# A change to a kernel

A Trainium2 kernel in Tile. Each change is traced through the code before it is run; then its result is given, and at the end why.

## The inputs

The reference program's inputs, by name, type and shape:

~~~text
x: float32 [16, 64, 64, 128]
L0_conv_wf0: float32 [128, 128]
L0_conv_uf0: float32 [128, 128]
L0_conv_bf0: float32 [128]
L0_conv_wf1: float32 [128, 128]
L0_conv_uf1: float32 [128, 128]
L0_conv_bf1: float32 [128]
L0_conv_wi: float32 [128, 128]
L0_conv_ui: float32 [128, 128]
L0_conv_bi: float32 [128]
L0_conv_wo: float32 [128, 128]
L0_conv_uo: float32 [128, 128]
L0_conv_bo: float32 [128]
L0_conv_wc: float32 [128, 128]
L0_conv_uc: float32 [128, 128]
L0_conv_bc: float32 [128]
L1_attn_gamma: float32 [128]
L1_attn_beta: float32 [128]
L1_attn_w_qkv: float32 [128, 384]
L1_attn_w_out: float32 [128, 128]
L1_attn_b_out: float32 [128]
L1_attn_conv_w: float32 [8, 1, 33, 1]
L1_ffn_W: float32 [128, 128]
L1_ffn_V: float32 [128, 128]
L1_ffn_gamma: float32 [128]
L1_ffn_beta: float32 [128]
~~~

## The kernel

This version passes the check below. Parts that the changes do not touch are left out, as marked.

~~~python
from contextlib import ExitStack
import concourse.bass as bass
import concourse.tile as tile
from concourse import bass_isa, mybir
from concourse.masks import make_identity
from concourse._compat import with_exitstack
F32 = mybir.dt.float32
AF = mybir.ActivationFunctionType
ALU = mybir.AluOpType
AX = mybir.AxisListType
PSUM = bass.MemoryType.PSUM
DRAM = bass.MemoryType.DRAM
P = 128
EPS = 1e-5
def inv_std(nc, pool, out, var, mhalf, tag):
    p, n = var.shape
    ve = pool.tile([P, n], F32, tag=f"{tag}_ve", name=f"{tag}_ve")
    nc.gpsimd.tensor_scalar(ve[:p], var, EPS, None, ALU.add)
    nc.gpsimd.tensor_tensor(out, ve[:p], mhalf[:p, :n], ALU.pow)
def group_stats(nc, tc, x, ident, mhalf, gmean, grstd):
    B, D0, D1, F = x.shape
    N = D0 * D1
    K = N // P
    GS = 4
    with ExitStack() as ctx:
        cp = ctx.enter_context(tc.tile_pool(name="gs_c", bufs=1))
        ld = ctx.enter_context(tc.tile_pool(name="gs_ld", bufs=3))
        sp = ctx.enter_context(tc.tile_pool(name="gs_s", bufs=2))
        ps = ctx.enter_context(tc.tile_pool(name="gs_ps", bufs=4, space=PSUM))
        ps1 = ctx.enter_context(tc.tile_pool(name="gs_ps1", bufs=1, space=PSUM))
        avg = cp.tile([P, P], F32, name="gs_avg")
# ... lines 32 to 37 left out
        mv = cp.tile([P, B, 2], F32, name="gs_mv")
        for b in range(B):
            xb = ld.tile([P, K, F], F32, tag="xb", name="gs_xb")
            nc.sync.dma_start(out=xb, in_=x[b].rearrange("i j f -> (i j) f").rearrange("(p k) f -> p k f", k=K))
            st = sp.tile([P, K // 4, 6], F32, tag="st", name="gs_st")
            for q in range(K // 4):
                tp = ps.tile([P, 4, P], F32, tag="tp", name="gs_tp")
                for k in range(4):
                    nc.tensor.transpose(tp[:, k, :], xb[:, 4 * q + k, :], ident)
                nc.vector.bn_stats(st[:, q, :], tp.rearrange("p k n -> p (k n)"))
            nc.vector.bn_aggr(mv[:, b, :], st.rearrange("p q s -> p (q s)"))
        mean = cp.tile([P, B], F32, name="gs_mean")
        nc.vector.tensor_copy(mean, mv[:, :, 0])
        mg = ps1.tile([P, B], F32, tag="mg", name="gs_mg")
        nc.tensor.matmul(mg, avg, mean, start=True, stop=True)
        nc.vector.tensor_copy(gmean, mg)
        dev = cp.tile([P, B], F32, name="gs_dev")
# ... lines 55 to 57 left out
        vg = ps1.tile([P, B], F32, tag="vg", name="gs_vg")
        nc.tensor.matmul(vg, avg, dev, start=True, stop=True)
        var = cp.tile([P, B], F32, name="gs_var")
        nc.vector.tensor_copy(var, vg)
        inv_std(nc, cp, grstd, var, mhalf, "gs")
def lstm_grid(nc, tc, x, w, u, bias, ident, mhalf, gmean, grstd, t1, acc):
    B, D0, D1, F = x.shape
    S = 2
    HB = B // S
    T = P // HB
    NC = D0 * HB
    KT = NC // P
    AHEAD = 5
    xv = x.rearrange("b i j f -> (i j) b f")
    tv = t1.rearrange("b n f -> n b f")
    with ExitStack() as ctx:
        cp = ctx.enter_context(tc.tile_pool(name="ls_c", bufs=1))
        ld = ctx.enter_context(tc.tile_pool(name="ls_ld", bufs=AHEAD + 4))
        wk = ctx.enter_context(tc.tile_pool(name="ls_wk", bufs=2))
        sm = ctx.enter_context(tc.tile_pool(name="ls_sm", bufs=4))
        ps_z = ctx.enter_context(tc.tile_pool(name="ls_psz", bufs=5, space=PSUM))
        ps_t = ctx.enter_context(tc.tile_pool(name="ls_pst", bufs=1, space=PSUM))
        wt, ut, bt = [], [], []
        for g in range(5):
            a = cp.tile([P, P], F32, name=f"ls_w{g}")
            nc.sync.dma_start(out=a, in_=w[g])
            wt.append(a)
            a = cp.tile([P, P], F32, name=f"ls_u{g}")
            nc.sync.dma_start(out=a, in_=u[g])
            ut.append(a)
            a = cp.tile([P, 1], F32, name=f"ls_b{g}")
            nc.sync.dma_start(out=a, in_=bias[g].rearrange("(p o) -> p o", o=1))
            bt.append(a)
        hs = [cp.tile([P, S, D0 + 1, HB], F32, name=f"ls_h{k}") for k in range(2)]
        cs = [cp.tile([P, S, D0 + 1, HB], F32, name=f"ls_cell{k}") for k in range(2)]
        for a in (*hs, *cs, acc):
            nc.vector.memset(a, 0.0)
        rows = [cp.tile([P, KT, 2 * F + 4], F32, name=f"ls_tt{k}") for k in range(7)]
# ... lines 96 to 99 left out
        def unit(t, d, s0, s1):
            v = Unit()
            v.t, v.d, v.s0, v.s1, v.ns = t, d, s0, s1, s1 - s0
            v.lo, v.hi = max(0, d - D1 + 1), min(d, D0 - 1) + 1
            v.n = v.hi - v.lo
            v.len = v.n * HB
# ... lines 106 to 109 left out
            whole = sum(r[2] == T for r in runs)
            v.parts = [(P, 0, whole)] if whole else []
            v.parts += [(runs[-1][2] * HB, whole, len(runs))] if whole < len(runs) else []
            def part(a, first):
                return a[:, s0:s1, first : first + v.n].rearrange("p s c b -> p s (c b)")
            hp, hn = hs[(d + 1) % 2], hs[d % 2]
            before, now = cs[(d + 1) % 2], cs[d % 2]
            v.hu, v.hl, v.ho = part(hp, v.lo), part(hp, v.lo + 1), part(hn, v.lo + 1)
            v.cu, v.cl, v.co = part(before, v.lo), part(before, v.lo + 1), part(now, v.lo + 1)
            v.tt = rows[t % len(rows)]
            v.z, v.a = {}, {}
            return v
        def view(v, a):
            return a[:, : v.cols].rearrange("p (s x) -> p s x", s=v.ns)
        def span(v, s, i, c):
            return slice((s - v.s0) * v.len + (i - v.lo) * HB, (s - v.s0) * v.len + (i - v.lo + c) * HB)
        def at(v, s, i, c):
            r = v.d + (D1 - 1) * i
            return slice(r, r + (D1 - 1) * (c - 1) + 1, D1 - 1), slice(s * HB, s * HB + HB)
        def norm(v, a):
            return a[:, v.s0 * HB : v.s1 * HB].rearrange("p (s b) -> p s b", b=HB)[:, :, None, :].to_broadcast([P, v.ns, v.n, HB])
        def load(v):
            v.xt = ld.tile([P, KT, F], F32, tag="xt", name="ls_xt")
            for k, s, i, c in v.tiles:
                nc.sync.dma_start(out=v.xt[: c * HB, k, :], in_=xv[at(v, s, i, c)])
        def enter(v):
            xp = ps_t.tile([P, NC], F32, tag="xp", name="ls_xp")
            for k, s, i, c in v.tiles:
                q = c * HB
                nc.tensor.transpose(xp[:, span(v, s, i, c)], v.xt[:q, k, :], ident[:q, :q])
            v.xn = wk.tile([P, NC], F32, tag="xn", name="ls_xn", bufs=4)[:, : v.cols]
            a = v.xn.rearrange("p (s c b) -> p s c b", s=v.ns, b=HB)
            nc.vector.tensor_tensor(
                a, xp[:, : v.cols].rearrange("p (s c b) -> p s c b", s=v.ns, b=HB), norm(v, gmean), ALU.subtract
            )
            nc.gpsimd.tensor_tensor(a, a, norm(v, grstd), ALU.mult)
        def add_states(v):
            v.hsum = view(v, wk.tile([P, NC], F32, tag="hsum", name="ls_hsum"))
            nc.vector.tensor_add(v.hsum, v.hu, v.hl)
        def gate_x(v, g):
            v.z[g] = ps_z.tile([P, NC], F32, tag="z", name="ls_z")
            nc.tensor.matmul(v.z[g][:, : v.cols], wt[g], v.xn, start=True, stop=False)
        def gate_h(v, g):
            hin = (v.hu, v.hl)[g] if g < 2 else v.hsum
            nc.tensor.matmul(view(v, v.z[g]), ut[g], hin, start=False, stop=True)
            a = wk.tile([P, NC], F32, tag=f"g{g}", name=f"ls_g{g}", bufs=3)
            nc.scalar.activation(a[:, : v.cols], v.z[g][:, : v.cols], AF.Tanh if g == 4 else AF.Sigmoid, bias=bt[g])
            v.a[g] = view(v, a)
        def turn(v):
            hq = ps_t.tile([P, KT, P], F32, tag="hq", name="ls_hq")
            for k, s, i, c in v.tiles:
                q = c * HB
                j = (i - v.lo) * HB
                nc.tensor.transpose(hq[:q, k, :], v.ho[:, s - v.s0, j : j + q], ident)
            for q, k0, k1 in v.parts:
                nc.vector.tensor_add(v.tt[:q, k0:k1, 0:F], hq[:q, k0:k1, :], v.xt[:q, k0:k1, :])
        def measure(v):
            for k, s, i, c in v.tiles:
                q = c * HB
                st = sm.tile([P, 6], F32, tag="st", name="ls_st")
                nc.vector.bn_stats(st[:q], v.tt[:q, k, 0:F])
                nc.vector.bn_aggr(v.tt[:q, k, F : F + 2], st[:q])
        def factors(v):
            k = len(v.tiles)
            mean, var = v.tt[:, 0:k, F], v.tt[:, 0:k, F + 1]
            ve = sm.tile([P, 2, KT], F32, tag="ve", name="ls_ve")
            nc.gpsimd.tensor_scalar(ve[:, 0, :k], var, EPS, None, ALU.add)
            nc.gpsimd.tensor_scalar(ve[:, 1, :k], var, 1.0 + EPS, EPS * EPS, ALU.mult, ALU.add)
            nc.gpsimd.tensor_tensor(v.tt[:, 0:k, F + 2], ve[:, 0, :k], mhalf[:, :k], ALU.pow)
            nc.gpsimd.tensor_tensor(v.tt[:, 0:k, F + 3], ve[:, 1, :k], mhalf[:, :k], ALU.pow)
            v.nb = sm.tile([P, KT], F32, tag="nb", name="ls_nb")
            nc.gpsimd.tensor_tensor(v.nb[:, :k], mean, v.tt[:, 0:k, F + 3], ALU.mult)
            nc.gpsimd.tensor_scalar(v.nb[:, :k], v.nb[:, :k], -1.0, None, ALU.mult)
        def normalise(v):
            for k, s, i, c in v.tiles:
                q = c * HB
                nc.scalar.activation(
                    v.tt[:q, k, F + 4 :], v.tt[:q, k, 0:F], AF.Identity, bias=v.nb[:q, k : k + 1],
                    scale=v.tt[:q, k, F + 3 : F + 4],
                )
        def store(v):
            for k, s, i, c in v.tiles:
                nc.sync.dma_start(out=tv[at(v, s, i, c)], in_=v.tt[: c * HB, k, :])
        def collect(v):
            yq = ps_t.tile([P, NC], F32, tag="yq", name="ls_yq")
            for k, s, i, c in v.tiles:
                q = c * HB
                nc.tensor.transpose(yq[:, span(v, s, i, c)], v.tt[:q, k, F + 4 :], ident[:q, :q])
            ar = acc[:, v.lo : v.hi, v.s0 * HB : v.s1 * HB].rearrange("p c (s b) -> p s c b", b=HB)
            nc.vector.tensor_add(ar, ar, yq[:, : v.cols].rearrange("p (s c b) -> p s c b", s=v.ns, b=HB))
        units, ready = [], {-1: []}
        for d in range(D0 + D1 - 1):
            n = min(d, D0 - 1) + 1 - max(0, d - D1 + 1)
            halves = [(0, S)] if n * B <= NC else [(s, s + 1) for s in range(S)]
            last = [v for v in units if v.d == d - 1]
            for s0, s1 in halves:
                v = unit(len(units), d, s0, s1)
                units.append(v)
                t = max([p.t for p in last if p.s0 < s1 and s0 < p.s1], default=-1)
                ready.setdefault(t, []).append(v)
        def get(t):
            return units[t] if 0 <= t < len(units) else None
        def slot(t):
            v, p1, p2, p3, p4, after, nxt = (get(t + j) for j in (0, -1, -2, -3, -4, 1, 2))
            if far := get(t + AHEAD):
                load(far)
            if v:
                for g in (0, 1, 2, 4, 3):
# ... lines 218 to 247 left out
        ):
            for t in range(AHEAD):
                load(units[t])
            for t in range(2):
                enter(units[t])
# ... lines 253 to 258 left out
def column(nc, pool, vec, name):
    a = pool.tile([P, 1], F32, name=name)
    nc.sync.dma_start(out=a, in_=vec.rearrange("(p o) -> p o", o=1))
    return a
def head_mask(nc, pool, heads):
    mask = pool.tile([P, heads], F32, name="head_mask")
    nc.gpsimd.memset(mask, 1.0)
    dh = P // heads
    for base, sign in ((0, 1), (dh - 1, -1)):
        nc.gpsimd.affine_select(
            out=mask, in_=mask, compare_op=ALU.is_ge, fill=0.0, base=base,
            pattern=[[-dh * sign, heads]], channel_multiplier=sign,
        )
    return mask
def by_head(nc, pool, src, mask, name, bufs=None):
    heads, m = mask.shape[1], src.shape[1]
    a = pool.tile([P, heads, m], F32, tag=name, name=name, bufs=bufs)
    nc.gpsimd.tensor_tensor(
        a, src[:, None, :].to_broadcast([P, heads, m]), mask[:, :, None].to_broadcast([P, heads, m]), ALU.mult
    )
    return a
def landmarks(nc, tc, acc, gamma, beta, wqkv, mask, ident, ql, kl, pinvT):
    B, M = ql.shape[1:]
    H = mask.shape[1]
    NP = H // 2
    ITERS = 6
    GI = 2
    NG = B // GI
    GROUP = 4
    halves = [slice(0, M), slice(M, P)]
    with ExitStack() as ctx:
        cp = ctx.enter_context(tc.tile_pool(name="lm_c", bufs=1))
        wk = ctx.enter_context(tc.tile_pool(name="lm_wk", bufs=GROUP))
        ps = ctx.enter_context(tc.tile_pool(name="lm_ps", bufs=8, space=PSUM))
        def bank():
            return ps.tile([P, GI * NP, M], F32, tag="bank", name="lm_bank")
        def work(tag):
            return wk.tile([P, GI * NP, M], F32, tag=tag, name=f"lm_{tag}")
        gm = cp.tile([P, 1], F32, name="lm_gm")
        nc.vector.tensor_scalar(gm, gamma, 1.0 / M, None, ALU.mult)
        xl = cp.tile([P, M, B], F32, name="lm_xl")
        nc.vector.tensor_scalar(xl, acc, gm, beta, ALU.mult, ALU.add)
        step = 512 // B
        for w, (dst, scale) in enumerate(((ql, 0.25), (kl, 1.0))):
            for i in range(0, M, step):
                p = ps.tile([P, step, B], F32, tag="bank", name="lm_bank")
                nc.tensor.matmul(p, wqkv[:, w * P : (w + 1) * P], xl[:, i : i + step, :], start=True, stop=True)
                nc.scalar.activation(dst[:, :, i : i + step].rearrange("p b i -> p i b"), p, AF.Copy, scale=scale)
        eye = cp.tile([P, M], F32, name="lm_eye")
        nc.vector.tensor_add(eye, ident[:, 0:M], ident[:, M:P])
        eyes = []
        for v in (7.0, 15.0, 13.0):
            t = cp.tile([P, GI * NP, M], F32, name=f"lm_eye{int(v)}")
            nc.vector.tensor_scalar(t, eye[:, None, :].to_broadcast([P, GI * NP, M]), v, None, ALU.mult)
            eyes.append(t)
        def each(f):
            for m in range(GI * NP):
                for r in halves:
                    f(m, r)
        def turned(a):
            p = bank()
            each(lambda m, r: nc.tensor.matmul(p[r, m, :], a[r, m, :], eye[r, :], start=True, stop=True))
            return p
        def products(lhsT, rhs):
            p = bank()
            each(lambda m, r: nc.tensor.matmul(p[r, m, :], lhsT[r, m, :], rhs[r, m, :], start=True, stop=True))
            return p
        X = cp.tile([P, NG, GI * NP, M], F32, name="lm_x")
        XT = cp.tile([P, NG, GI * NP, M], F32, name="lm_xt")
        sums = cp.tile([P, 2, NG, GI * NP], F32, name="lm_sums")
        for k in range(NG):
            s = bank()
            for g in range(GI):
                b = k * GI + g
                qm = by_head(nc, wk, ql[:, b, :], mask, "lm_qm")
                for n in range(NP):
                    nc.tensor.matmul(s[:, g * NP + n, :], qm[:, 2 * n : 2 * n + 2, :], kl[:, b, :], start=True, stop=True)
            mx = wk.tile([P, GI * NP], F32, tag="mx", name="lm_mx")
            nc.vector.tensor_reduce(mx, s, AX.X, ALU.max)
            e = work("e")
            nc.vector.tensor_tensor(e, s, mx[:, :, None].to_broadcast([P, GI * NP, M]), ALU.subtract)
            nc.scalar.activation(e, e, AF.Exp)
            nc.vector.tensor_reduce(mx, e, AX.X, ALU.add)
            nc.vector.reciprocal(mx, mx)
            nc.vector.tensor_tensor(X[:, k], e, mx[:, :, None].to_broadcast([P, GI * NP, M]), ALU.mult)
            nc.scalar.copy(XT[:, k], turned(X[:, k]))
            nc.vector.tensor_reduce(sums[:, 0, k], X[:, k], AX.X, ALU.add, apply_absolute_value=True)
            nc.vector.tensor_reduce(sums[:, 1, k], XT[:, k], AX.X, ALU.add, apply_absolute_value=True)
        top = cp.tile([P, 2], F32, name="lm_top")
        nc.vector.tensor_reduce(top, sums.rearrange("p s b n -> p s (b n)"), AX.X, ALU.max)
        nc.gpsimd.partition_all_reduce(top, top, P, bass_isa.ReduceOp.max)
        z_scale = cp.tile([P, 1], F32, name="lm_zscale")
        nc.vector.tensor_mul(z_scale, top[:, 0:1], top[:, 1:2])
        nc.vector.reciprocal(z_scale, z_scale)
        def eye_minus(i, p, tag):
            a = work(tag)
            nc.vector.scalar_tensor_tensor(
                a.rearrange("p n m -> p (n m)"), p.rearrange("p n m -> p (n m)"), -1.0,
                eyes[i].rearrange("p n m -> p (n m)"), ALU.mult, ALU.add,
            )
            return a
        for k0 in range(0, NG, GROUP):
            ks = range(k0, min(k0 + GROUP, NG))
            z, zT = {}, {}
            for k in ks:
# ... lines 364 to 366 left out
            for it in range(ITERS):
# ... lines 368 to 381 left out
                for k in ks:
                    if it + 1 < ITERS:
                        t = turned(zT[k])
                        z[k] = work("z")
                        nc.vector.tensor_copy(z[k], t)
                    else:
                        for g in range(GI):
                            nc.sync.dma_start(
                                out=pinvT[k * GI + g],
                                in_=zT[k][:, g * NP : (g + 1) * NP, :].rearrange("p n m -> p (n m)"),
                            )
def conv_bands(nc, tc, conv_w, dram, ident, bands, edges):
    H, _, KS, _ = conv_w.shape
    E = edges.shape[2]
    row = H * 3 * P
    with ExitStack() as ctx:
        sp = ctx.enter_context(tc.tile_pool(name="cb_s", bufs=1))
        ps = ctx.enter_context(tc.tile_pool(name="cb_ps", bufs=2, space=PSUM))
        flat = dram.tile([P * (row + 1)], F32, name="cb_flat")
        zero = sp.tile([P, row + 1], F32, name="cb_zero")
        nc.vector.memset(zero, 0.0)
        nc.sync.dma_start(out=flat.rearrange("(m c) -> m c", m=P), in_=zero)
        first = P - KS // 2
        nc.sync.dma_start(
            out=flat.rearrange("(m c) -> m c", m=P)[:, :row].rearrange("m (h c) -> m h c", h=H)[:, :, first : first + KS],
            in_=conv_w.rearrange("h a k c -> (a c) h k").to_broadcast([P, H, KS]),
        )
        tm = sp.tile([P, H, 3, P], F32, name="cb_tm")
        nc.sync.dma_start(out=tm.rearrange("m h s p -> m (h s p)"), in_=flat[: P * row].rearrange("(m c) -> m c", m=P))
        for h in range(H):
            t = ps.tile([P, 3, P], F32, tag="t", name="cb_t")
# ... lines 413 to 417 left out
def attention(nc, tc, t1, gamma, beta, wqkv, w_out, b_out, conv_w, ffn_w, mask, ident, mhalf, dram, ql, kl, pinvT, t2, wx, wx_stats):
    B, N, _ = t1.shape
    F = P
    H = mask.shape[1]
    M = kl.shape[2]
    DH = F // H
    K = N // P
    C = 4
    Q = K // C
    NP = H // 2
    E = W2 = 2 * DH
    GC = C * P
    BF = mybir.dt.bfloat16
    with ExitStack() as ctx:
        cp = ctx.enter_context(tc.tile_pool(name="at_c", bufs=1))
        bands = cp.tile([P, H, P], F32, name="bands")
        edges = cp.tile([P, H, E], F32, name="edges")
        conv_bands(nc, tc, conv_w, dram, ident, bands, edges)
        big = ctx.enter_context(tc.tile_pool(name="at_big", bufs=2))
        wk = ctx.enter_context(tc.tile_pool(name="at_wk", bufs=1))
        sm = ctx.enter_context(tc.tile_pool(name="at_sm", bufs=2))
        ps_q = ctx.enter_context(tc.tile_pool(name="at_psq", bufs=3, space=PSUM))
        ps_s = ctx.enter_context(tc.tile_pool(name="at_pss", bufs=2, space=PSUM))
        def twin():
            return ps_q.tile([P, 2, GC], F32, tag="twin", name="at_twin")
        def bank(shape):
            return ps_s.tile(shape, F32, tag="bank", name="at_bank")
        wo = cp.tile([P, F], F32, name="at_wo")
        nc.sync.dma_start(out=wo, in_=w_out)
        bo = cp.tile([P, F], F32, name="at_bo")
        nc.sync.dma_start(out=bo, in_=b_out.rearrange("(o f) -> o f", o=1).to_broadcast([P, F]))
        wf = cp.tile([P, P], F32, name="at_wf")
        nc.sync.dma_start(out=wf, in_=ffn_w)
        t = bank([P, C, P])
        nc.tensor.transpose(t[:, 0, :], wf, ident)
        wfT = cp.tile([P, P], F32, name="at_wfT")
        nc.vector.tensor_copy(wfT, t[:, 0, :])
        ones = cp.tile([P, W2], F32, name="at_ones")
        nc.vector.memset(ones, 1.0)
        ones_b = cp.tile([P, P], BF, name="at_onesb")
        nc.vector.memset(ones_b, 1.0)
        nth = cp.tile([P, 3], F32, name="at_nth")
        nc.vector.tensor_reduce(nth, ident.rearrange("p (n s) -> p s n", n=NP)[:, 0:3, :], AX.X, ALU.add)
        minus = cp.tile([P, 2, M], F32, name="at_minus")
        nc.vector.tensor_scalar(minus, nth[:, 0:2, None].to_broadcast([P, 2, M]), -1.0, None, ALU.mult)
        heads = cp.tile([P, 2, DH], F32, name="at_heads")
# ... lines 464 to 466 left out
        vs = [cp.tile([P, H, K, DH], F32, name=f"at_vh{k}") for k in range(2)]
        R = cp.tile([P, K, H, DH], F32, name="at_R")
        split = cp.tile([P, NP, W2], F32, name="at_split")
        nc.vector.memset(split, 0.0)
        tops, avs = [], []
        for k in range(2):
            a = cp.tile([P, NP, W2, C], F32, name=f"at_top{k}")
            nc.vector.memset(a, 0.0)
            tops.append(a)
            a = cp.tile([P, NP, 2, DH], F32, name=f"at_av{k}")
            nc.vector.memset(a, 0.0)
            avs.append(a)
        def quarter(n):
            return slice(n * W2, (n + 1) * W2)
        class Image:
            pass
        class Group:
            pass
        def prepare(b):
            im = Image()
            im.b = b
            im.VH = vs[b % 2]
            im.groups = []
            for g in range(Q):
                gr = Group()
                gr.im, gr.g = im, g
                gr.tiles, gr.cols = slice(C * g, C * g + C), slice(g * GC, (g + 1) * GC)
                im.groups.append(gr)
            return im
        def projected(im):
            im.qm = by_head(nc, wk, ql[:, im.b, :], mask, "at_qm", 2).rearrange("p h m -> p (h m)")
            im.mxq = sm.tile([P, NP, Q], F32, tag="mxq", name="at_mxq")
        def attended(im):
            im.km = by_head(nc, wk, kl[:, im.b, :], mask, "at_km", 2).rearrange("p h m -> p (h m)")
            im.PB = wk.tile([P, NP, M], F32, tag="pb", name="at_pb")
            nc.sync.dma_start(out=im.PB.rearrange("p n m -> p (n m)"), in_=pinvT[im.b])
        def load(gr):
            gr.xh = wk.tile([P, C, F], F32, tag="xh", name="at_xh", bufs=3)
            nc.sync.dma_start(out=gr.xh, in_=t1[gr.im.b, gr.cols, F + 4 :].rearrange("(k p) f -> p k f", p=P))
        def load_sum(gr):
            gr.T = wk.tile([P, C, F + 4], F32, tag="T", name="at_T", bufs=3)
            nc.sync.dma_start(out=gr.T, in_=t1[gr.im.b, gr.cols, 0 : F + 4].rearrange("(k p) f -> p k f", p=P))
        def carry(gr):
            T, x = gr.T, gr.T[:, :, 0:F]
            nb = sm.tile([P, 2, C], F32, tag="nb", name="at_nb")
            nc.gpsimd.tensor_tensor(nb[:, 1], T[:, :, F], T[:, :, F + 2], ALU.mult)
            nc.gpsimd.tensor_scalar(nb[:, 0], T[:, :, F + 2], 1.0, None, ALU.add)
            for c in range(C):
                nc.gpsimd.tensor_scalar(
                    x[:, c, :], x[:, c, :], nb[:, 0, c : c + 1], nb[:, 1, c : c + 1], ALU.mult, ALU.subtract
                )
            nc.gpsimd.tensor_tensor(x, x, bo[:, None, :].to_broadcast([P, C, F]), ALU.add)
        def turn(gr):
            p = bank([P, C, P])
            for c in range(C):
                nc.tensor.transpose(p[:, c, :], gr.xh[:, c, :], ident)
            gr.xT = wk.tile([P, GC], F32, tag="xT", name="at_xT")
            nc.scalar.activation(gr.xT, p.rearrange("p c n -> p (c n)"), AF.Identity, bias=beta, scale=gamma)
        def project_keys(gr):
            p = bank([P, GC])
            nc.tensor.matmul(p, wqkv[:, P : 2 * P], gr.xT, start=True, stop=True)
            gr.KT = big.tile([P, GC], F32, tag="KT", name="at_KT", bufs=Q + 1)
            nc.scalar.copy(gr.KT, p)
        def project_queries(gr):
            p = bank([P, GC])
            nc.tensor.matmul(p, wqkv[:, 0:P], gr.xT, start=True, stop=True)
            gr.QT = big.tile([P, GC], F32, tag="QT", name="at_QT", bufs=2 * Q + 1)
            nc.scalar.mul(gr.QT, p, 0.25)
        def project_values(gr):
            p = bank([P, C, F])
            for c in range(C):
                nc.tensor.matmul(p[:, c], gr.xT[:, c * P : (c + 1) * P], wqkv[:, 2 * P : 3 * P], start=True, stop=True)
            gr.V = big.tile([P, C, F], F32, tag="V", name="at_v", bufs=Q + 1)
            nc.scalar.copy(gr.V, p)
            nc.scalar.copy(gr.im.VH[:, :, gr.tiles, :].rearrange("p h k d -> p k h d"), p.rearrange("p k (h d) -> p k h d", h=H))
        def greatest(gr):
            s = [twin(), twin()]
            for n in range(NP):
                nc.tensor.matmul(
                    s[n // 2][:, n % 2], gr.im.qm[quarter(n), n * P : (n + 1) * P], gr.KT[quarter(n)], start=True, stop=True
                )
            for i in range(2):
                nc.vector.tensor_reduce(gr.im.mxq[:, 2 * i : 2 * i + 2, gr.g], s[i], AX.X, ALU.max)
        def shift(im):
            mx = sm.tile([P, NP], F32, tag="mx", name="at_mx")
            nc.vector.tensor_reduce(mx, im.mxq, AX.X, ALU.max)
            part = sm.tile([P, NP], BF, tag="part", name="at_part")
            nc.vector.tensor_scalar(part, mx, -1.0, None, ALU.mult)
            nc.vector.tensor_copy(split[:, :, 0], part)
            nc.vector.scalar_tensor_tensor(mx, mx, -1.0, split[:, :, 0], ALU.mult, ALU.subtract)
            part = sm.tile([P, NP], BF, tag="part", name="at_part")
            nc.vector.tensor_copy(part, mx)
            nc.vector.tensor_copy(split[:, :, 1], part)
            nc.vector.tensor_tensor(split[:, :, 2], mx, split[:, :, 1], ALU.subtract)
        def turn_shift(im):
            p = bank([P, P])
            nc.tensor.transpose(p, split.rearrange("p n s -> p (n s)"), ident)
            im.minus = wk.tile([P, P], BF, tag="minus", name="at_minus3")
            nc.scalar.copy(im.minus, p)
            im.sums = sm.tile([P, P], F32, tag="sums", name="at_sums")
            im.total = wk.tile([P, NP, P], F32, tag="total", name="at_total")
        def weigh(gr):
# ... lines 569 to 581 left out
            gr.e = wk.tile([P, NP, C, P], F32, tag="e", name="at_e")
            gr.s = s
        def weights(gr, i):
            nc.scalar.activation(
                gr.e[:, 2 * i : 2 * i + 2].rearrange("p n c m -> p (n c m)"), gr.s[i].rearrange("p n m -> p (n m)"), AF.Exp
            )
        def values(gr):
# ... lines 589 to 596 left out
            if gr.g == 0:
                nc.vector.tensor_copy(im.sums, p)
            else:
                nc.vector.tensor_tensor(im.sums, p, im.sums, ALU.add)
        def add_weights(gr):
            e, total = gr.e, gr.im.total
            if gr.g == 0:
                nc.gpsimd.tensor_tensor(total, e[:, :, 0, :], e[:, :, 1, :], ALU.add)
            for c in range(0 if gr.g else 2, C):
                nc.gpsimd.tensor_tensor(total, total, e[:, :, c, :], ALU.add)
        def convolve(im, half, pair, js=(0, 1)):
# ... lines 608 to 611 left out
            for j in js:
                h = 2 * pair + j
                vh = im.VH[:, h]
                nc.tensor.matmul(cv[:, j], bands[:, h, :], vh[:, lo:hi], start=True, stop=True)
                first, last = slice(0, E), slice(P - E, P)
                for rows, tok, d in ((last, first, -1), (first, last, 1)):
                    a, z = max(lo, -d), min(hi, K - d)
                    nc.tensor.matmul(
                        cv[tok, j, a - lo : z - lo], edges[rows, h, :], vh[rows, a + d : z + d],
# ... lines 621 to 624 left out
        def gather(im):
# ... lines 626 to 630 left out
            rs = sm.tile([P, NP], F32, tag="rs", name="at_rs")
            nc.vector.reciprocal(rs, at[:, 1, :].rearrange("p (n c) -> p n c", n=NP)[:, :, 0])
            for j in range(2):
                rows = slice(j * M, (j + 1) * M)
                nc.vector.tensor_tensor(
                    im.AV[rows, :, j, :], at[rows, 0, :].rearrange("p (n j d) -> p n j d", n=NP, j=2)[:, :, j, :],
                    rs[rows, :, None].to_broadcast([M, NP, DH]), ALU.mult,
                )
        def combine(im):
            p = bank([P, NP, W2])
            for n in range(NP):
                for j in range(2):
                    r = slice(j * M, (j + 1) * M)
                    nc.tensor.matmul(p[r, n], im.PB[r, n, :], im.AV[r, n], start=True, stop=True)
            im.G = wk.tile([P, NP, W2], F32, tag="G", name="at_G", bufs=2)
            nc.vector.tensor_copy(im.G, p)
        def compare(gr):
            s = [twin(), twin()]
            for c in range(C):
                for n in range(NP):
                    nc.tensor.matmul(
                        s[n // 2][:, n % 2, c * P : (c + 1) * P], gr.QT[quarter(n), c * P : (c + 1) * P],
                        gr.im.km[quarter(n), n * P : (n + 1) * P], start=True, stop=True,
                    )
            gr.top = tops[gr.g % 2]
            gr.s = s
        def topmost(gr, i):
            nc.vector.tensor_reduce(
                gr.top[:, 2 * i : 2 * i + 2, 0:2, :].rearrange("p n j c -> p n c j"),
                gr.s[i].rearrange("p n (c j m) -> p n c j m", c=C, j=2), AX.X, ALU.max,
            )
        def turn_top(gr):
            p = bank([P, C, P])
            for c in range(C):
                nc.tensor.transpose(p[:, c, :], gr.top[:, :, :, c].rearrange("p n s -> p (n s)"), ident)
            gr.tT = wk.tile([P, GC], F32, tag="topT", name="at_topT")
            nc.scalar.copy(gr.tT, p.rearrange("p c n -> p (c n)"))
        def soften(gr):
# ... lines 669 to 676 left out
            gr.eT = wk.tile([P, NP, GC], F32, tag="eT", name="at_eT", bufs=1)
# ... lines 678 to 681 left out
        def attend(gr):
# ... lines 683 to 688 left out
            dT = wk.tile([P, GC // 32, 2, DH], F32, tag="dT", name="at_dT", bufs=1)
            nc.vector.transpose(dT.rearrange("p t j d -> p (t j d)"), den)
            rT = sm.tile([P, GC // 32, 2], F32, tag="rT", name="at_rT")
            nc.vector.reciprocal(rT, dT[:, :, :, 0])
            rd = wk.tile([P, GC // 32, 2, DH], F32, tag="dT", name="at_rd", bufs=1).rearrange("p t j d -> p (t j d)")
            nc.vector.transpose(rd, rT[:, :, :, None].to_broadcast([P, GC // 32, 2, DH]))
            gr.oT = wk.tile([P, GC], F32, tag="oT", name="at_oT", bufs=2)
            nc.vector.tensor_tensor(gr.oT, o, rd, ALU.mult)
        def add_convolved(gr):
            p = gr.den.rearrange("p (c n) -> p c n", c=C)
            for c in range(C):
                nc.tensor.transpose(p[:, c, :], R[:, C * gr.g + c].rearrange("p h d -> p (h d)"), ident)
            nc.vector.tensor_tensor(gr.oT, p.rearrange("p c n -> p (c n)"), gr.oT, ALU.add)
        def output(gr):
            p = bank([P, C, F])
            for c in range(C):
                nc.tensor.matmul(p[:, c, :], gr.oT[:, c * P : (c + 1) * P], wo, start=True, stop=True)
            gr.u = wk.tile([P, C, F], F32, tag="u", name="at_u", bufs=2)
            nc.vector.tensor_tensor(gr.u, p, gr.T[:, :, 0:F], ALU.add)
            nc.sync.dma_start(out=t2[gr.im.b, gr.cols, :].rearrange("(k p) f -> p k f", p=P), in_=gr.u)
        def measure(gr):
            mu = sm.tile([P, C, 2], F32, tag="mu", name="at_mu")
            for c in range(C):
                st = sm.tile([P, 6], F32, tag="st", name="at_st")
                nc.vector.bn_stats(st, gr.u[:, c, :])
                nc.vector.bn_aggr(mu[:, c, :], st)
            gr.r3 = r3 = sm.tile([P, C], F32, tag="r3", name="at_r3")
            inv_std(nc, sm, r3, mu[:, :, 1], mhalf, "at3")
            gr.nb = nb = sm.tile([P, C], F32, tag="nb3", name="at_nb3")
            nc.gpsimd.tensor_tensor(nb, mu[:, :, 0], r3, ALU.mult)
            nc.gpsimd.tensor_scalar(nb, nb, -1.0, None, ALU.mult)
        def normalise(gr):
            gr.z = wk.tile([P, C, F], F32, tag="z", name="at_z")
            for c in range(C):
                nc.scalar.activation(
                    gr.z[:, c, :], gr.u[:, c, :], AF.Identity, bias=gr.nb[:, c : c + 1], scale=gr.r3[:, c : c + 1]
                )
        def turn_output(gr):
            p = bank([P, C, P])
            for c in range(C):
                nc.tensor.transpose(p[:, c, :], gr.z[:, c, :], ident)
            gr.zT = wk.tile([P, GC], F32, tag="zT", name="at_zT", bufs=1)
            nc.scalar.copy(gr.zT, p.rearrange("p c n -> p (c n)"))
        def feed(gr):
            p = bank([P, GC])
            nc.tensor.matmul(p, wfT, gr.zT, start=True, stop=True)
            nc.vector.bn_stats(wx_stats[:, gr.im.b * Q + gr.g, :], p)
            fx = wk.tile([P, GC], F32, tag="fx", name="at_fx", bufs=1)
            nc.scalar.copy(fx, p)
            nc.sync.dma_start(out=wx[gr.im.b, :, gr.cols], in_=fx)
        images = {b: prepare(b) for b in range(B)}
        def group(s):
            b, g = divmod(s, Q)
            return images[b].groups[g] if b in images else None
        def step(s):
            b, q = divmod(s, Q)
            new, mid, cur, prev = group(s), group(s - Q), group(s - 2 * Q), group(s - 2 * Q - 1)
            conv = (images.get(b - 2), 1, q) if q < Q // 2 else (images.get(b - 1), 0, q - Q // 2)
            early = q == Q // 2 - 1
            if cur:
# ... lines 749 to 756 left out
            if cur:
                topmost(cur, 1)
            if mid and q == 0:
                turn_shift(mid.im)
            if conv[0] and early:
                convolve(*conv)
            if new:
                project_queries(new)
                project_values(new)
            if prev:
                output(prev)
            if cur and q == 0:
                gather(cur.im)
            if prev:
# ... lines 771 to 776 left out
            if mid:
                weights(mid, 1)
                add_weights(mid)
            if conv[0] and not early:
                convolve(*conv, (0,))
            if new:
                greatest(new)
                if q == Q - 1:
                    shift(new.im)
            if prev:
                normalise(prev)
            if conv[0] and not early:
                convolve(*conv, (1,))
            if cur and q == 0:
                combine(cur.im)
            if cur:
                soften(cur)
            if mid:
                values(mid)
            if prev:
                turn_output(prev)
            if after := group(s + 1):
                turn(after)
            if cur:
                attend(cur)
            if prev:
                feed(prev)
            if q == Q - 1:
                if b + 1 in images:
                    projected(images[b + 1])
                if b - 1 in images:
                    attended(images[b - 1])
            if after := group(s + 3):
                load(after)
            if after := group(s + 2 - 2 * Q):
                load_sum(after)
        with tc.manual_schedule(
            engines={mybir.EngineType.PE, mybir.EngineType.DVE, mybir.EngineType.Activation, mybir.EngineType.Pool}
        ):
            projected(images[0])
            for g in range(3):
                load(group(g))
            turn(group(0))
            for s in range(Q * (B + 2) + 1):
                step(s)
def recurrence(nc, tc, wx, wx_stats, t2, ffn_v, gamma, beta, ident, mhalf, out):
    B, H, N = wx.shape
    CH = P
    L = N // CH
    S = 8
    NB = L // S
    GI = 2
    LANES = 4
    WARM = 12
    AGREE = 2.0 ** -18
    NG = B // GI
    STEPS = WARM + L
    APART = STEPS // LANES
    with ExitStack() as ctx:
        cp = ctx.enter_context(tc.tile_pool(name="rc_c", bufs=1))
        vT = cp.tile([P, P], F32, name="rc_vT")
        scale = cp.tile([P, 1], F32, name="rc_scale")
        shift = cp.tile([P, 1], F32, name="rc_shift")
        res = cp.tile([P, NG], F32, name="rc_res")
        with ExitStack() as fast:
            wp = fast.enter_context(tc.tile_pool(name="rc_wp", bufs=LANES + 1))
            tp = fast.enter_context(tc.tile_pool(name="rc_tp", bufs=3))
            st = fast.enter_context(tc.tile_pool(name="rc_st", bufs=LANES))
            ps_z = fast.enter_context(tc.tile_pool(name="rc_psz", bufs=4, space=PSUM))
            ps_t = fast.enter_context(tc.tile_pool(name="rc_pst", bufs=4, space=PSUM))
            v = cp.tile([P, P], F32, name="rc_v")
            nc.sync.dma_start(out=v, in_=ffn_v)
            vp = ps_t.tile([P, 4, P], F32, tag="t", name="rc_t")
            nc.tensor.transpose(vp[:, 0, :], v, ident)
            nc.vector.tensor_copy(vT, vp[:, 0, :])
            mv = cp.tile([P, 2], F32, name="rc_mv")
            nc.vector.bn_aggr(mv, wx_stats.rearrange("p c s -> p (c s)"))
            inv_std(nc, cp, scale, mv[:, 1:2], mhalf, "rc")
            nc.vector.tensor_mul(scale, scale, gamma)
            nc.vector.tensor_mul(shift, mv[:, 0:1], scale)
            nc.vector.tensor_sub(shift, beta, shift)
            class Group:
                pass
            def load(g):
                gr = Group()
                gr.g = g
                gr.images = slice(g * GI, (g + 1) * GI)
                gr.w = wp.tile([P, GI, CH, L], F32, tag="w", name="rc_w")
                for i in range(GI):
                    nc.sync.dma_start(out=gr.w[:, i].rearrange("p c l -> p (c l)"), in_=wx[g * GI + i])
                gr.tt = {}
                return gr
            def rows(a, gr, k):
                return a[gr.images].rearrange("b (c l) f -> c b l f", l=L)[:, :, k * S : (k + 1) * S, :]
            def load_sum(gr, k):
                gr.tt[k] = tp.tile([P, GI, S, H], F32, tag="tt", name="rc_tt")
                nc.sync.dma_start(out=gr.tt[k], in_=rows(t2, gr, k))
            def begin(gr):
                gr.a = st.tile([P, GI, CH], F32, tag="a", name="rc_a")
                gr.b = st.tile([P, GI, CH], F32, tag="b", name="rc_b")
                gr.y0 = st.tile([P, GI, CH], F32, tag="y0", name="rc_y0")
                for t in (gr.a, gr.b, gr.y0):
                    nc.vector.memset(t[:, :, 0:1], 0.0)
                gr.last = None
            def product(gr):
                gr.z = None
                if gr.last is not None:
                    gr.z = ps_z.tile([P, GI, CH], F32, tag="z", name="rc_z")
                    nc.tensor.matmul(gr.z, vT, gr.last, start=True, stop=True)
            def state(gr, n):
                if n < WARM:
                    w, z = gr.w[:, :, 0 : CH - 1, L - WARM + n], slice(1, CH)
                    gr.last = gr.y0 if n == WARM - 1 else (gr.a, gr.b)[n % 2]
                    y = gr.last[:, :, 1:CH]
                else:
                    w, z = gr.w[:, :, :, n - WARM], slice(0, CH)
                    gr.last = y = w
                if gr.z is None:
                    nc.scalar.activation(y, w, AF.Sigmoid, bias=shift, scale=scale)
                else:
                    nc.vector.scalar_tensor_tensor(y, w, scale, gr.z[:, :, z], ALU.mult, ALU.add)
                    nc.scalar.activation(y, y, AF.Sigmoid, bias=shift)
            def turn(gr, s):
                yp = ps_t.tile([P, GI, 2, P], F32, tag="t", name="rc_t")
                for i in range(GI):
                    for j in range(2):
                        nc.tensor.transpose(yp[:, i, j, :], gr.w[:, i, :, s + j], ident)
                k, r = divmod(s, S)
                tt = gr.tt[k][:, :, r : r + 2, :]
                nc.vector.tensor_add(tt, yp, tt)
                if r == S - 2:
                    nc.sync.dma_start(out=rows(out, gr, k), in_=gr.tt[k])
            def check(gr):
                d = gr.a[:, :, 1:CH]
                nc.vector.tensor_sub(d, gr.y0[:, :, 1:CH], gr.last[:, :, 0 : CH - 1])
                nc.vector.tensor_reduce(res[:, gr.g : gr.g + 1], d, AX.XY, ALU.max, apply_absolute_value=True)
            starts = [APART * (g % LANES) + (STEPS + 1) * (g // LANES) for g in range(NG)]
            groups, loaded = {}, 0
            with tc.manual_schedule(
                engines={mybir.EngineType.PE, mybir.EngineType.DVE, mybir.EngineType.Activation, mybir.EngineType.Pool}
            ):
                for t in range(max(starts) + STEPS + 1):
                    while loaded < NG and starts[loaded] - APART <= t:
                        groups[loaded] = load(loaded)
                        loaded += 1
                    live = [(groups[g], t - starts[g]) for g in range(NG) if 0 <= t - starts[g] <= STEPS]
                    for gr, n in live:
                        if n == 0:
                            begin(gr)
                        if n < STEPS:
                            product(gr)
                    for gr, n in live:
                        if n < STEPS:
                            state(gr, n)
                    for gr, n in live:
                        s = n - WARM
                        if s + S // 2 >= 0 and (s + S // 2) % S == 0 and (s + S // 2) // S < NB:
                            load_sum(gr, (s + S // 2) // S)
                        if s > 0 and s % 2 == 0:
                            turn(gr, s - 2)
                        if n == STEPS:
                            check(gr)
        worst = cp.tile([P, 1], F32, name="rc_worst")
        nc.vector.tensor_reduce(worst, res, AX.X, ALU.max)
        nc.gpsimd.partition_all_reduce(worst, worst, P, bass_isa.ReduceOp.max)
        flag = cp.tile([P, 1], mybir.dt.int32, name="rc_flag")
        nc.vector.tensor_scalar(flag, worst, AGREE, None, ALU.is_gt)
        again = nc.values_load(flag[0:1, 0:1], min_val=0, max_val=1)
        with tc.If(again != 0):
            in_order(nc, tc, wx, t2, vT, scale, shift, ident, out)
def in_order(nc, tc, wx, t2, vT, scale, shift, ident, out):
    B, H, N = wx.shape
    SB = 512 // B
    with ExitStack() as ctx:
        cp = ctx.enter_context(tc.tile_pool(name="io_c", bufs=1))
        ld = ctx.enter_context(tc.tile_pool(name="io_ld", bufs=1))
        wk = ctx.enter_context(tc.tile_pool(name="io_wk", bufs=1))
        ps_z = ctx.enter_context(tc.tile_pool(name="io_psz", bufs=4, space=PSUM))
        ps_t = ctx.enter_context(tc.tile_pool(name="io_pst", bufs=2, space=PSUM))
        state = cp.tile([P, B], F32, name="io_state")
        nc.vector.memset(state, 0.0)
        with tc.For_i(0, N, P) as n0:
            wt = ld.tile([P, B, P], F32, tag="wt", name="io_wt")
            nc.gpsimd.dma_start(out=wt, in_=wx[:, :, bass.ds(n0, P)].rearrange("b h t -> h b t"))
            tt = ld.tile([P, B, H], F32, tag="tt", name="io_tt")
            nc.gpsimd.dma_start(out=tt, in_=t2[:, bass.ds(n0, P), :].rearrange("b t f -> t b f"))
            ws = wk.tile([P, P, B], F32, tag="ws", name="io_ws")
            nc.gpsimd.tensor_scalar(ws, wt.rearrange("p b t -> p t b"), scale, shift, ALU.mult, ALU.add)
            ys = wk.tile([P, P, B], F32, tag="ys", name="io_ys")
            last = state
            for s in range(0, P, SB):
                z = ps_z.tile([P, SB, B], F32, tag="z", name="io_z")
                nc.tensor.matmul(z, ident, ws[:, s : s + SB, :], start=True, stop=True)
                for t in range(SB):
                    nc.tensor.matmul(z[:, t, :], vT, last, start=False, stop=True, skip_group_check=True)
                    last = ys[:, s + t, :]
                    nc.scalar.activation(last, z[:, t, :], AF.Sigmoid)
            nc.vector.tensor_copy(state, last)
            for b in range(0, B, 4):
                yp = ps_t.tile([P, 4, P], F32, tag="t", name="io_t")
                for k in range(4):
                    nc.tensor.transpose(yp[:, k, :], ys[:, :, b + k], ident)
                nc.vector.tensor_add(tt[:, b : b + 4, :], yp, tt[:, b : b + 4, :])
            nc.gpsimd.dma_start(out=out[:, bass.ds(n0, P), :].rearrange("b t f -> t b f"), in_=tt)
GATES = ("f0", "f1", "i", "o", "c")
_INS = (
# ... lines 983 to 987 left out
_OUTS = [((16, 64, 64, 128), "float32")]
@with_exitstack
def kernel_body(ctx: ExitStack, tc: tile.TileContext, ins: dict, out: bass.AP):
# ... lines 991 to 993 left out
    N = D0 * D1
    HEADS = ins["L1_attn_conv_w"].shape[0]
    const = ctx.enter_context(tc.tile_pool(name="const", bufs=1))
    dram = ctx.enter_context(tc.tile_pool(name="scratch", bufs=1, space=DRAM))
    ident = const.tile([P, P], F32, name="ident")
    make_identity(nc, ident)
    mhalf = const.tile([P, 32], F32, name="mhalf")
    nc.gpsimd.memset(mhalf, -0.5)
    mask = head_mask(nc, const, HEADS)
    wqkv = const.tile([P, 3 * P], F32, name="wqkv")
    nc.sync.dma_start(out=wqkv, in_=ins["L1_attn_w_qkv"])
    gamma, beta, fgamma, fbeta = (
        column(nc, const, ins[f"L1_{k}"], k) for k in ("attn_gamma", "attn_beta", "ffn_gamma", "ffn_beta")
    )
    t1 = dram.tile([B, N, 2 * F + 4], F32, name="t1")
    t2 = dram.tile([B, N, F], F32, name="t2")
    wx = dram.tile([B, P, N], F32, name="wx")
    pinvT = dram.tile([B, P, HEADS // 2 * D0], F32, name="pinvT")
    wx_stats = const.tile([P, B * N // 512, 6], F32, name="wx_stats")
    with tc.tile_pool(name="lmk", bufs=1) as lmk:
        ql = lmk.tile([P, B, D0], F32, name="ql")
        kl = lmk.tile([P, B, D0], F32, name="kl")
        with tc.tile_pool(name="first", bufs=1) as first:
            acc = first.tile([P, D0, B], F32, name="acc")
            gmean = first.tile([P, B], F32, name="gmean")
            grstd = first.tile([P, B], F32, name="grstd")
# ... lines 1020 to 1023 left out
        attention(
            nc, tc, t1, gamma, beta, wqkv, ins["L1_attn_w_out"], ins["L1_attn_b_out"], ins["L1_attn_conv_w"],
            ins["L1_ffn_W"], mask, ident, mhalf, dram, ql, kl, pinvT, t2, wx, wx_stats,
        )
    recurrence(
        nc, tc, wx, wx_stats, t2, ins["L1_ffn_V"], fgamma, fbeta, ident, mhalf, out.rearrange("b i j f -> b (i j) f")
    )
def kernel(**inputs):
# ... lines 1032 to 1036 left out
    for name in _INS:
        a = _np.ascontiguousarray(inputs[name])
        arrays[f"in_{name}_dram"] = a
        args[name] = nc.dram_tensor(f"in_{name}_dram", a.shape, mybir.dt.from_np(a.dtype), kind="ExternalInput").ap()
    outs = [
        nc.dram_tensor(f"out_{i}_dram", shape, mybir.dt.from_np(_np.dtype(dtype)), kind="ExternalOutput").ap()
# ... lines 1043 to 1049 left out
~~~

## The check

Each version is built for the chip and then run in the instruction-level simulator with its race detector on. The run must end, and the outputs must be finite and agree with the reference within bounds. A version can fail by a data race, a semaphore race, a deadlock, NaN or inf, wrong values, a read of memory that it has not written, or a refusal by the build. The simulator fills memory that was never written with NaN and refuses most reads of bytes that still belong to an earlier tile. Tile gives a tile its slot at its first write; tiles of one tag take their slots in the order in which the code first writes them, while other ready work may be reordered; a deadlock over slots is found when the kernel is built.

## Change 1, to the kernel above

~~~diff
--- before.py
+++ after.py
@@ -823,15 +823,17 @@
     B, H, N = wx.shape
     CH = P
     L = N // CH
-    S = 8
+    S = 4
+    AHEAD = 3
     NB = L // S
     GI = 2
     LANES = 4
+    PARTS = 8
     WARM = 12
     AGREE = 2.0 ** -18
     NG = B // GI
     STEPS = WARM + L
-    APART = STEPS // LANES
+    APART = 9
     with ExitStack() as ctx:
         cp = ctx.enter_context(tc.tile_pool(name="rc_c", bufs=1))
         vT = cp.tile([P, P], F32, name="rc_vT")
@@ -840,8 +842,8 @@
         res = cp.tile([P, NG], F32, name="rc_res")
         with ExitStack() as fast:
             wp = fast.enter_context(tc.tile_pool(name="rc_wp", bufs=LANES + 1))
-            tp = fast.enter_context(tc.tile_pool(name="rc_tp", bufs=3))
-            st = fast.enter_context(tc.tile_pool(name="rc_st", bufs=LANES))
+            tp = fast.enter_context(tc.tile_pool(name="rc_tp", bufs=8))
+            st = fast.enter_context(tc.tile_pool(name="rc_st", bufs=2))
             ps_z = fast.enter_context(tc.tile_pool(name="rc_psz", bufs=4, space=PSUM))
             ps_t = fast.enter_context(tc.tile_pool(name="rc_pst", bufs=4, space=PSUM))
             v = cp.tile([P, P], F32, name="rc_v")
@@ -857,15 +859,17 @@
             nc.vector.tensor_sub(shift, beta, shift)
             class Group:
                 pass
-            def load(g):
+            def place(g):
                 gr = Group()
                 gr.g = g
                 gr.images = slice(g * GI, (g + 1) * GI)
                 gr.w = wp.tile([P, GI, CH, L], F32, tag="w", name="rc_w")
-                for i in range(GI):
-                    nc.sync.dma_start(out=gr.w[:, i].rearrange("p c l -> p (c l)"), in_=wx[g * GI + i])
                 gr.tt = {}
                 return gr
+            def load_part(gr, n):
+                i, k = divmod(n, PARTS // GI)
+                part = slice(k * N * GI // PARTS, (k + 1) * N * GI // PARTS)
+                nc.sync.dma_start(out=gr.w[:, i].rearrange("p c l -> p (c l)")[:, part], in_=wx[gr.g * GI + i, :, part])
             def rows(a, gr, k):
                 return a[gr.images].rearrange("b (c l) f -> c b l f", l=L)[:, :, k * S : (k + 1) * S, :]
             def load_sum(gr, k):
@@ -874,7 +878,7 @@
             def begin(gr):
                 gr.a = st.tile([P, GI, CH], F32, tag="a", name="rc_a")
                 gr.b = st.tile([P, GI, CH], F32, tag="b", name="rc_b")
-                gr.y0 = st.tile([P, GI, CH], F32, tag="y0", name="rc_y0")
+                gr.y0 = st.tile([P, GI, CH], F32, tag="y0", name="rc_y0", bufs=LANES + 1)
                 for t in (gr.a, gr.b, gr.y0):
                     nc.vector.memset(t[:, :, 0:1], 0.0)
                 gr.last = None
@@ -911,14 +915,18 @@
                 nc.vector.tensor_sub(d, gr.y0[:, :, 1:CH], gr.last[:, :, 0 : CH - 1])
                 nc.vector.tensor_reduce(res[:, gr.g : gr.g + 1], d, AX.XY, ALU.max, apply_absolute_value=True)
             starts = [APART * (g % LANES) + (STEPS + 1) * (g // LANES) for g in range(NG)]
-            groups, loaded = {}, 0
+            due = [starts[g - LANES - 1] + STEPS + 1 if g > LANES else starts[g] - 2 * APART for g in range(NG)]
+            groups = {}
             with tc.manual_schedule(
                 engines={mybir.EngineType.PE, mybir.EngineType.DVE, mybir.EngineType.Activation, mybir.EngineType.Pool}
             ):
                 for t in range(max(starts) + STEPS + 1):
-                    while loaded < NG and starts[loaded] - APART <= t:
-                        groups[loaded] = load(loaded)
-                        loaded += 1
+                    for g in range(NG):
+                        if t == max(due[g], 0):
+                            groups[g] = place(g)
+                        for n in range(PARTS):
+                            if t == max(due[g] + n, 0):
+                                load_part(groups[g], n)
                     live = [(groups[g], t - starts[g]) for g in range(NG) if 0 <= t - starts[g] <= STEPS]
                     for gr, n in live:
                         if n == 0:
@@ -930,8 +938,8 @@
                             state(gr, n)
                     for gr, n in live:
                         s = n - WARM
-                        if s + S // 2 >= 0 and (s + S // 2) % S == 0 and (s + S // 2) // S < NB:
-                            load_sum(gr, (s + S // 2) // S)
+                        if s + AHEAD >= 0 and (s + AHEAD) % S == 0 and (s + AHEAD) // S < NB:
+                            load_sum(gr, (s + AHEAD) // S)
                         if s > 0 and s % 2 == 0:
                             turn(gr, s - 2)
                         if n == STEPS:
~~~

### Trace

**Step 1. The hunks in order.**
- Constants: `S` 8→4, `AHEAD = 3`, `PARTS = 8`, and `APART` from 44 // 4 = 11 to 9. These alter the `tt` tile shape, the load timing and `starts`.
- Pools: `rc_tp` goes from 3 to 8 bufs. `rc_st` goes from 4 to 2 bufs, which covers tags `a` and `b`, while `y0` gets `bufs=LANES + 1` = 5 at its call.
- `load` becomes `place` (creates tile `w`) plus `load_part` (one DMA on sync per slice of `w`).
- Main loop: `due` decides when `place` and the eight `load_part` calls run.
- `load_sum` triggers at `s + AHEAD` instead of `s + S // 2`.
- PSUM pools, `product`, `state`, `turn` and the body of `check` are not edited.

**Step 2. Numbers.** The output shape gives B = 16 and N = 64·64 = 4096. So L = 32, NB = 8, NG = 8, STEPS = 44. `starts` = 0, 9, 18, 27, 45, 54, 63, 72. A group is live for n = 0..44.

**Step 3. Do the slices cover `w`?** `divmod(n, 4)` gives i = 0 for n = 0..3 and i = 1 for n = 4..7. `part` is `slice(k*1024, (k+1)*1024)`, k = 0..3, so it covers 0..4096 exactly. Destination and `wx[gr.g * GI + i, :, part]` are both [128, 1024] F32. The operands are legal and the sync DMA touches only DRAM and SBUF. Every byte of `w` is written under its own name, provided all eight calls run.

**Step 4. Do all eight run before the first read?** `due` for g = 0..4 is starts − 18: −18, −9, 0, 9, 27. For g = 5..7 it is starts[g−5] + 45: 45, 54, 63. Groups 0 and 1 have `max(due + n, 0)` = 0 for every n up to 7, so all their slices go out at t = 0. Group 2 has t = 0..7 against start 18. Group 3 has 9..16 against 27. Group 4 has 27..34 against 45. Group 5 has 45..52 against 54, group 6 has 54..61 against 63, and group 7 has 63..70 against 72. `place` precedes `load_part` in the same trip. The first `state` read (column 20 at n = 0) comes after the loads in the code, so Tile orders it. No unwritten read here.

**Step 5. Do the five `w` slots suffice?** Group 5 takes group 0's slot with its first DMA at t = 45. Group 0's last accesses, `turn(gr, 30)` and `check`, are at t = 44. Group 6 starts at 54 against 53, and group 7 at 63 against 62. Each new write comes after the last old access, so this closes.

**Step 6. `tt` tiles.** `load_sum` for k runs at s = 4k − 3: first n = 9 (k = 0), last s = 25 (k = 7). `turn(gr, s - 2)` first runs at s = 2 on k = 0, r = 0. Tile k is finished at s = 4k + 4 by the turn with r = 2 = `S - 2`, which also stores it. The last turn is 30, at s = 32: k = 7, r = 2, inside a dimension of 4. Tile k + 2 is loaded at s = 4k + 5, after tile k's store was issued. So at most two per lane are held, eight over four lanes, which matches `bufs=8`. Closed.

**Step 7. Space, which is near the limit.** `w`: 5·32768 = 163840. `tt`: 8·(2·4·128·4) = 32768. `a` and `b`: 4·1024 = 4096. `y0`: 5·1024 = 5120. That makes 205824. Constants, with small tiles rounded to 32 B: `ident` 512, `mhalf` 128, `mask` 32, `wqkv` 1536, four columns 128, `wx_stats` 3072, so 5408. `rc_c`: `vT` and `v` 1024, plus `scale`, `shift`, `res`, `mv`, `rc_ve`, `worst` and `flag` at 32 each, 1248. The total is 212480. The Trainium skill's SBUF page gives 224 − 16, about 208 KiB, of which about 212,800 B can be used. It fits by about 300 B on the printed allocations; the kernel's lines are partly left out, so a small doubt stays.

**Step 8. Is `y0` with five slots enough?** `begin` for group 5 at t = 54 reuses group 0's tile, last read by `check` at 44. Group 4 has its own fifth slot. Closed.

**Step 9. Is `b` with two slots enough?** `(gr.a, gr.b)[n % 2]` writes `b` last at n = 9, and `product` at n = 10 reads it. Group 2 begins at t = 18, when group 0's `b` was last read at t = 10. Group 3 begins at 27 and group 1's last read is at 19. Group 4 begins at 45 against 28. Closed.

**Step 10. Is `a` the same?** In `state`, `a` is last written at n = 10 and read by `product` at n = 11, which would suggest a life of twelve trips. But `check` contains the unedited line `d = gr.a[:, :, 1:CH]`, then `nc.vector.tensor_sub(d, ...)` and a `tensor_reduce` of `d`. That is at n = STEPS = 44. So `a` lives for n = 0..44, like `y0`.

Group 0 first writes its `a` at t = 0 and group 1 at t = 9, so both slots are taken. At t = 18 `begin` of group 2 issues `nc.vector.memset(t[:, :, 0:1], 0.0)` on a third `a`. A release depends on all accessors of the tile, so group 0's slot is free only after its `check` at t = 44, and group 1's only after t = 53.

**Step 11. Can that `check` run ahead of the memset?** Both are on DVE, which `tc.manual_schedule` lists among its engines, holding it to the written order. The Trainium skill's PSUM page describes the VectorE queue as strict FIFO. Independently of order, data forbids it for the other lanes' progress only partly, but the fixed DVE order is decisive: group 0's own `scalar_tensor_tensor` calls for n ≥ 18 stand behind the memset, and `check` needs their results. The memset waits on `check`, and `check` waits behind the memset. This is a cycle.

The former `bufs=LANES` was consistent with this: group 4's `begin` at t = 45 followed group 0's `check` at t = 44.

**Step 12. PSUM.** At most four groups issue `product` in one trip, because group 0 ends at 44 and group 4 starts at 45. `ps_z` has 4 banks and `ps_t` has 4, eight in all. `yp` is 2·2·128·4 = 2048 B, one bank. Unchanged.

**Step 13. Weighing.** The cycle on tag `a` at group 2's `begin` is certain on every schedule and is found at the build, before any simulated instruction. The narrow space margin is only a weak alternative leading to a build refusal. The forecast is a deadlock over the two slots of tag `a`, held by the scratch use in `check`.

Verdict before the run: it deadlocks (chance of passing: 4 in 100).

### Result

The version deadlocked.

~~~text
DeadlockException: Deadlock detected!
Tile rc_a_48906 (needed by I-48909, InstMemset from kernel.py::883) is waiting for a slot of tag 'a' of pool 'rc_st' (bufs=2); all of that tag's slots are held by rc_a_48753, rc_a_48803.
Tile rc_tt_49138 (needed by I-49139, InstDMACopy from kernel.py::877) is waiting for a slot of tag 'tt' of pool 'rc_tp' (bufs=8); all of that tag's slots are held by rc_tt_48850, rc_tt_48900, rc_tt_48923, rc_tt_48968, rc_tt_48988, rc_tt_49039, rc_tt_49066, rc_tt_49095.
Tile rc_w_49571 (needed by I-49572, InstDMACopy from kernel.py::872) is waiting for a slot of tag 'w' of pool 'rc_wp' (bufs=5); all of that tag's slots are held by rc_w_48733, rc_w_48742, rc_w_48751, rc_w_48799, rc_w_49068.
If the tiles on a line above must be live at the same time, raise bufs= for their tag or give some of them another tag.
  line 1053, in kernel: with tile.TileContext(nc) as tc:
~~~

## Trying a fix

Steps 10 and 11 found it: `rc_a_48906`, wanted by `InstMemset` I-48909, is group 2's `a`, and `rc_a_48753` and `rc_a_48803` are those of groups 0 and 1. The repair must end `a` at its last `product`; `y0` lives until `check` anyway and can hold the difference.

~~~diff
--- before.py
+++ after.py
@@ -912,5 +912,5 @@
                     nc.sync.dma_start(out=rows(out, gr, k), in_=gr.tt[k])
             def check(gr):
-                d = gr.a[:, :, 1:CH]
+                d = gr.y0[:, :, 1:CH]
                 nc.vector.tensor_sub(d, gr.y0[:, :, 1:CH], gr.last[:, :, 0 : CH - 1])
                 nc.vector.tensor_reduce(res[:, gr.g : gr.g + 1], d, AX.XY, ALU.max, apply_absolute_value=True)
~~~

With `d` on `y0`, the last read of `a` is `product` at n = 11: group 2 begins at 18 against 11, group 3 at 27 against 20. The subtraction overwrites its first operand at identical addresses, and only the reduction reads it later. `y0` keeps five slots, and no byte is added to step 7's 212480. The waits on `tt` and `w` follow from the stall by steps 5 and 6. What remains is the space margin of about 300 B and the changed slices. Chance of passing: 90 in 100.

The patched version passed the check.

The run confirms that with `d` on `y0` two slots of `a` suffice, that no second fault was hidden and that the space holds; the patched version was not run on a chip. The patch cures the fault and keeps the whole change. It gives up only the values of `y0` after `check`, which nothing reads. A scratch tile of its own would also do, if `y0` went down to four slots to make room.

## Why change 1 failed

The rule is in the section on the check: a tile waits at its first write for a slot, and a cycle through such a wait stops the build. Here the other part of the cycle is the fixed DVE order. The slot of `a` comes free only after the last access to the tile, scratch use included. Before the change `bufs=LANES` gave `a` four slots, and group 4 began at t = 45, one trip after group 0's `check`.

On a chip. The build stops while the instructions are being ordered, so no program exists and nothing reaches a chip.

The trace in hindsight. Step 10 decided it: it followed `a` past its last recurrence read into `check`. The message confirms it, and the patched version, which moves only that scratch use, passed.

Steps 5, 6 and 9, recounted, hold; the patched version keeps those slot counts. Step 8 holds with a slot to spare: group 4 begins at 45 after group 0's `check` at 44, and group 5 at 54 after group 1's at 53, so four slots of `y0` would do. Step 7's total is unchanged by the patch, and the version fits.

To carry over. When a change cuts a tag's `bufs` to fit the tile's main use, follow every later use of that tile, scratch reuse in a final check included, and compare its last trip with the trip in which the tile that takes over its slot is first written. Where an engine's order is fixed, a last use that stands behind that write, or depends on work behind it, closes a cycle.
